# A change to a kernel

A Trainium2 kernel in raw Bass. Each change is traced through the code before it is run; then its result is given, and at the end why.

## The inputs

From the reference program:

~~~python
kernel_name = 'mk_dlrm_tower_d1_rec_r8_0f9653'
~~~

The reference program's inputs, by name, type and shape:

~~~text
dense_ctx: float32 [2048, 16]
ids: int32 [2048, 39]
tbl_0: float32 [125000, 16]
tbl_1: float32 [12500, 16]
tbl_2: float32 [1000, 16]
tbl_3: float32 [12500, 16]
tbl_4: float32 [12500, 16]
tbl_5: float32 [125000, 16]
tbl_6: float32 [125000, 16]
tbl_7: float32 [1250, 16]
tbl_8: float32 [1000, 16]
tbl_9: float32 [125000, 16]
tbl_10: float32 [1250, 16]
tbl_11: float32 [12500, 16]
tbl_12: float32 [12500, 16]
tbl_13: float32 [125000, 16]
tbl_14: float32 [1000, 16]
tbl_15: float32 [12500, 16]
tbl_16: float32 [1000, 16]
tbl_17: float32 [125000, 16]
tbl_18: float32 [1250, 16]
tbl_19: float32 [12500, 16]
tbl_20: float32 [1250, 16]
tbl_21: float32 [12500, 16]
tbl_22: float32 [1000, 16]
tbl_23: float32 [1250, 16]
tbl_24: float32 [1000, 16]
tbl_25: float32 [12500, 16]
tbl_26: float32 [125000, 16]
tbl_27: float32 [1250, 16]
tbl_28: float32 [1000, 16]
tbl_29: float32 [12500, 16]
tbl_30: float32 [125000, 16]
tbl_31: float32 [125000, 16]
tbl_32: float32 [1000, 16]
tbl_33: float32 [1250, 16]
tbl_34: float32 [1250, 16]
tbl_35: float32 [12500, 16]
tbl_36: float32 [1000, 16]
tbl_37: float32 [12500, 16]
tbl_38: float32 [125000, 16]
W_top1: float32 [272, 512]
b_top1: float32 [512]
W_top2: float32 [512, 256]
b_top2: float32 [256]
W_top3: float32 [256, 1]
L0_rec_W1: float32 [128, 39, 39]
L0_rec_b1: float32 [128]
L0_rec_W2: float32 [128, 128, 39]
L0_rec_b2: float32 [128]
~~~

## The kernel

This version passes the check below. Lines that stand in the diff are not repeated here, as marked.

~~~python
from contextlib import ExitStack
import concourse.bass as bass
from concourse import mybir
F32 = mybir.dt.float32
F32R = mybir.dt.float32r
I32 = mybir.dt.int32
ALU = mybir.AluOpType
ACT = mybir.ActivationFunctionType
AX = mybir.AxisListType
P = 128
M = 39
D = 16
S = 128
SHIFTS = (M + 1) // 2
PER = P // M
# ... lines 16 to 22 stand in the diff
RING = 5
SLOTS = QUAD * NB
ACT_BANKS = (0, 3, 5, 7)
BLOCKS = [min(BANK, M - BANK * n) for n in range(NB)]
ACT_BLOCKS = [BLOCKS[n] if n in ACT_BANKS else 0 for n in range(NB)]
DVE_BLOCKS = [0 if n in ACT_BANKS else BLOCKS[n] for n in range(NB)]
NA = sum(ACT_BLOCKS)
NF = sum(DVE_BLOCKS)
ACT_UPTO = [sum(ACT_BLOCKS[:n + 1]) for n in range(NB)]
DVE_UPTO = [sum(DVE_BLOCKS[:n + 1]) for n in range(NB)]
LEAVES = NA + 1
ADDS = 5
SETS = 4
LAG = 2
PAIR = 2 * D
QUADS = PAIR // QUAD
# ... lines 39 to 53 stand in the diff
        def sem(name):
            return ctx.enter_context(nc.semaphore(name))
        w2h = sb("w2h", [P, M * S], F32R)
        w2l = sb("w2l", [P, M * S], F32R)
        leaves = sb("leaves", [P, SETS, LEAVES, S])
        leaves_flat = leaves[:].rearrange("p a b c -> p (a b c)")
        w2f = leaves_flat[:, 0:M * S]
        w1c = sb("w1c", [P, KT, S])
        w1t = sb("w1t", [P, KT, S])
        ident = sb("ident", [P, P])
        b1c = sb("b1c", [P, 1])
# ... lines 65 to 72 stand in the diff
        x1h = sb("x1h", [P, 2, QUAD * P], F32R)
# ... lines 74 to 91 stand in the diff
        b_in = sem("b_in")
        mlp_in = sem("mlp_in")
# ... lines 94 to 106 stand in the diff
        x1_sum = sem("x1_sum")
        x1_set = sem("x1_set")
        high_set = sem("high_set")
        low_set = sem("low_set")
        z1q_set = sem("z1q_set")
        z1_set = sem("z1_set")
        bank_full = sem("bank_full")
        fma = sem("fma")
# ... lines 115 to 122 stand in the diff
        m_r1 = sem("m_r1")
        m_h2 = sem("m_h2")
# ... lines 125 to 133 stand in the diff
            if isinstance(v, int) and v <= 0:
                return
            eng.wait_ge(s, v)
        def iterations(eng, body):
            body(0, True, False)
# ... lines 139 to 148 stand in the diff
            sp.dma_start(w1t[0:KR, 1:KT, :], w1b[:, 1:KT, :]).then_inc(w1_in, 16)
            sp.dma_start(b1c[:, :], b1.rearrange("(p a) -> p a", a=1)).then_inc(b_in, 16)
            sp.dma_start(w2f, w2).then_inc(w2_in, 16)
            sp.dma_start(b2r[:, :], b2.rearrange("(a s) -> a s", a=1).broadcast_to([P, S])).then_inc(b_in, 16)
            sp.dma_start(wt1s[:, 0:2, :], wt1[0:2 * P, :].rearrange("(k p) n -> p k n", p=P)).then_inc(mlp_in, 16)
            sp.dma_start(wt1s[0:DN, 2, :], wt1[2 * P:2 * P + DN, :]).then_inc(mlp_in, 16)
            sp.dma_start(wt2s[:, :, :], wt2.rearrange("(k p) n -> p k n", p=P)).then_inc(mlp_in, 16)
# ... lines 156 to 171 stand in the diff
            pool.wait_ge(set_up, 1)
            pool.affine_select(out=ident[:, :], in_=ident[:, :], compare_op=ALU.not_equal, fill=1.0, base=0,
                               pattern=[[-1, P]], channel_multiplier=1).then_inc(set_up, 1)
            def gather(u, f0, f1):
                for f in range(f0, f1):
                    pool.indirect_dma_start(
                        out=emb[:, u, f * D:(f + 1) * D], out_offset=None, in_=tables[f],
                        in_offset=bass.IndirectOffsetOnAxis(ap=idx[:, u, f:f + 1], axis=0)).then_inc(gathered[u], 16)
            def body(it, first, last):
                for t in range(PAIR):
                    u, d = divmod(t, D)
                    ahead = 1 if d < EARLY else 2
                    blk = u + ahead
                    v = blk % 2
                    if not (last and blk > 1):
                        if d == EARLY:
                            wait(pool, idx_in[v], it, 16, 16 * (blk // 2 + 1))
                            wait(pool, x0_set, it, 2, blk - 1)
                    if d == D - 2:
                        wait(pool, z1q_set, it, QUADS, (u + 1) * 4)
                        wait(pool, z1_set, it, 2, u)
                        pool.tensor_tensor(z1q[:, u, 0:2, :], z1q[:, u, 0:2, :], z1q[:, u, 2:4, :], ALU.add).then_inc(z1h, 1)
                        wait(pool, z1h, it, 2, u + 1)
                        pool.tensor_tensor(z1q[:, u, 0, :], z1q[:, u, 0, :], z1q[:, u, 1, :], ALU.add).then_inc(z1_set, 1)
                    r = t % SETS
                    wait(pool, scaled, it, PAIR * NA, (t + 1) * NA)
                    wait(pool, fma, it, PAIR * NF, (t + 1) * NF)
                    steps = [(leaves[:, r, 0:8, :], leaves[:, r, 8:16, :]),
                             (leaves[:, r, 0:4, :], leaves[:, r, 4:8, :]),
                             (leaves[:, r, 0:2, :], leaves[:, r, 2:4, :]),
                             (leaves[:, r, 0, :], leaves[:, r, 1, :]),
                             (leaves[:, r, 0, :], leaves[:, r, 16, :])]
                    for k, (a, b) in enumerate(steps):
                        if k:
                            wait(pool, tree, it, PAIR * ADDS, t * ADDS + k)
                        pool.tensor_tensor(a, a, b, ALU.add).then_inc(tree, 1)
                    if not (last and blk > 1):
                        done = M - 15 if ahead == 2 else -15
                        gather(v, GATHERS[d] - done, GATHERS[d + 1] - done)
            pool.wait_ge(idx_in[0], 16)
            gather(0, 0, M)
            pool.wait_ge(idx_in[1], 16)
            gather(1, 0, 15)
            iterations(pool, body)
        @block.scalar
        def _(act):
            def arrange(it, u, blk):
                wait(act, gathered[u], it, 16 * M, 16 * M * (blk // 2 + 1))
# ... lines 220 to 241 stand in the diff
                act.activation(x1f[:, q % 2, :], ps[:, X1, :], ACT.Relu, bias=b1c[:, :]).then_inc(x1_set, 1)
# ... lines 243 to 260 stand in the diff
                            wait(act, bank_full, it, PAIRB, t * NB + n + 1)
                        for k in range(ACT_BLOCKS[n]):
                            a = (ACT_UPTO[n - 1] if n else 0) + k
                            m = n * BANK + k
                            slot = LEAVES - 1 if a == 0 else a - 1
                            act.activation(leaves[:, r, slot, :], ps[:, n % RING, k * S:(k + 1) * S], ACT.Copy,
                                           scale=x0[:, u, d, m:m + 1]).then_inc(scaled, 1)
                        s = (t % QUAD) * NB + n
# ... lines 269 to 320 stand in the diff
                wait(dve, bank_full, it, PAIRB, (q - 1) * SLOTS)
# ... lines 322 to 328 stand in the diff
                blk, d = divmod(t, D)
# ... lines 330 to 336 stand in the diff
                    dve.scalar_tensor_tensor(out=acc, in0=total, scalar=0.0, in1=acc, op0=ALU.max,
                                             op1=ALU.add).then_inc(x2_set, 1)
            def body(it, first, last):
                for t in range(PAIR):
                    u, d = divmod(t, D)
                    r = t % SETS
                    for n in range(NB):
                        if DVE_BLOCKS[n]:
                            wait(dve, bank_full, it, PAIRB, t * NB + n + 1)
                        for k in range(DVE_BLOCKS[n]):
                            f = (DVE_UPTO[n - 1] if n else 0) + k
                            m = n * BANK + k
                            own = leaves[:, r, LEAVES - 2 + f % 2, :]
                            start = own
                            if f == 0:
                                start = b2r[:, :]
                            elif f == 1:
                                wait(dve, scaled, it, PAIR * NA, t * NA + 1)
                            else:
                                wait(dve, fma, it, PAIR * NF, t * NF + f - 1)
                            dve.scalar_tensor_tensor(out=own, in0=ps[:, n % RING, k * S:(k + 1) * S],
                                                     scalar=x0[:, u, d, m:m + 1], in1=start,
                                                     op0=ALU.mult, op1=ALU.add).then_inc(fma, 1)
                        s = (t % QUAD) * NB + n
# ... lines 361 to 366 stand in the diff
                            multiply(it, q, (s - 5) // 3)
                        if s == 31:
                            split_x1(it, q)
# ... lines 370 to 431 stand in the diff
                            wait(pe, low_set, it, QUADS, q)
                            wait(pe, high_set, it, QUADS, q)
                        g = t * NB + n - RING
                        tt, nn = divmod(g, NB)
                        if nn in ACT_BANKS:
                            wait(pe, scaled, it, PAIR * NA, tt * NA + ACT_UPTO[nn])
                        else:
                            wait(pe, fma, it, PAIR * NF, tt * NF + DVE_UPTO[nn])
                        par, at = (t // QUAD) % 2, (t % QUAD) * P
                        hi, lo = x1h[:, par, at:at + P], x1l[:, par, at:at + P]
                        w = slice(n * BANK * S, (n * BANK + BLOCKS[n]) * S)
                        dst = ps[:, n % RING, 0:BLOCKS[n] * S]
                        pe.matmul(dst, hi, w2h[:, w], start=True, stop=False)
                        pe.matmul(dst, hi, w2l[:, w], start=False, stop=False)
# ... lines 446 to 496 stand in the diff
    from concourse.bass_utils import run_bass_kernel_spmd
    a = {k: np.asarray(v) for k, v in inputs.items()}
# ... lines 499 to 509 stand in the diff
    }
    arrays = {n: np.ascontiguousarray(x) for n, x in arrays.items()}
    nc = bacc.Bacc("TRN2", target_bir_lowering=False, num_devices=1)
# ... lines 513 to 519 stand in the diff
~~~

## The check

Each version is built for the chip and then run in the instruction-level simulator with its race detector on. The run must end, and the outputs must be finite and agree with the reference within bounds. A version can fail by a data race, a semaphore race, a deadlock, NaN or inf, wrong values, a read of memory that it has not written, or a refusal by the build. The simulator fills memory that was never written with NaN and refuses most reads of bytes that still belong to an earlier tile.

## Change 1, to the kernel above

~~~diff
--- before.py
+++ after.py
@@ -16,7 +16,10 @@
 KT = -(-SHIFTS // PER)
 KR = PER * M
 WIDE = M + SHIFTS - 1
-WINS = PER - 1 + SHIFTS
+LOW = 64
+TURNED = LOW + 1
+XR = LOW + WIDE
+USES = KT + 2
 QUAD = 4
 BANK = 4
 NB = -(-M // BANK)
@@ -39,15 +42,13 @@
 PAIRB = PAIR * NB
 EARLY = 9
 GATHERS = [(M - 15) * d // EARLY for d in range(EARLY + 1)] + [M - 15 + 15 * (d - EARLY) // (D - EARLY) for d in range(EARLY + 1, D + 1)]
-def cin_kernel(nc, tables, ids, dense_t, w1a, w1b, b1, w2, b2, wt1, bt1, wt2, bt2, wt3, out):
+def cin_kernel(nc, tables, ids, dense_t, sel, w1a, w1b, b1, w2, b2, wt1, bt1, wt2, bt2, wt3, out):
     B = ids.shape[0]
     NBLK = B // P
     ITERS = NBLK // 2
     DN = dense_t.shape[0]
     N1 = wt1.shape[1] // P
     N2 = wt2.shape[1] // P
-    CH = 512
-    NCH = B // CH
     with ExitStack() as ctx:
         def sb(name, shape, dt=F32):
             return ctx.enter_context(nc.sbuf_tensor(name, shape, dt))
@@ -65,8 +66,10 @@
         b2r = sb("b2r", [P, S])
         idx = sb("idx", [P, 2, M], I32)
         emb = sb("emb", [P, 2, M * D])
-        x0 = sb("x0", [P, 2, D, WIDE])
-        win = sb("win", [P, QUAD, WINS * M])
+        x0 = sb("x0", [P, 2, D, TURNED])
+        xs = sb("xs", [XR, QUAD * P], F32R)
+        sels = sb("sels", [XR, (KT + 1) * KR], F32R)
+        self_ = sb("self", [XR, (KT + 1) * KR])
         fac = sb("fac", [P, 2, QUAD * P])
         pair = sb("pair", [P, KT, QUAD * P])
         x1f = sb("x1f", [P, 2, QUAD * P])
@@ -74,18 +77,16 @@
         x1l = sb("x1l", [P, 2, QUAD * P], F32R)
         z1q = sb("z1q", [P, 2, QUAD, P])
         z2p = sb("z2p", [P, 2, S])
-        z1 = sb("z1", [P, NBLK, P])
-        z2 = sb("z2", [P, NBLK, S])
         wt1s = sb("wt1s", [P, 3, N1 * P])
         wt2s = sb("wt2s", [P, N1, N2 * P])
         wt3s = sb("wt3s", [P, N2])
         bt1s = sb("bt1s", [P, N1])
         bt2s = sb("bt2s", [P, N2])
-        dts = sb("dts", [DN, B])
-        yrow = pair[0:1, :, :].rearrange("p a b -> p (a b)")[:, 0:B]
-        z2t = leaves_flat[:, 0:2 * CH].rearrange("p (a c) -> p a c", a=2)
-        h1 = leaves_flat[:, 2 * CH:(2 + 2 * N1) * CH].rearrange("p (a m c) -> p a m c", a=2, m=N1)
-        h2 = leaves_flat[:, (2 + 2 * N1) * CH:(2 + 2 * N1 + 2 * N2) * CH].rearrange("p (a m c) -> p a m c", a=2, m=N2)
+        dts = sb("dts", [DN, 2, P])
+        z2t = sb("z2t", [S, P])
+        h1 = sb("h1", [P, N1, P])
+        h2 = sb("h2", [P, N2, P])
+        yrow = sb("yrow", [1, 2, P])
         ps = ctx.enter_context(nc.psum_tensor("ps", [P, 8, 512], F32))
         TR, X1 = RING, RING + 2
         w1_in = sem("w1_in")
@@ -94,13 +95,18 @@
         w2_in = sem("w2_in")
         set_up = sem("set_up")
         w1_zero = sem("w1_zero")
+        xs_zero = sem("xs_zero")
         w1_sum = sem("w1_sum")
         w2_high = sem("w2_high")
         w2_low = sem("w2_low")
         idx_in = [sem("idx_in0"), sem("idx_in1")]
         gathered = [sem("gathered0"), sem("gathered1")]
         x0_set = sem("x0_set")
-        win_set = sem("win_set")
+        sel_in = sem("sel_in")
+        sel_set = sem("sel_set")
+        dense_in = [sem("dense_in0"), sem("dense_in1")]
+        hi0_set = sem("hi0_set")
+        lo0_set = sem("lo0_set")
         turned = sem("turned")
         fac_set = sem("fac_set")
         pair_set = sem("pair_set")
@@ -115,8 +121,6 @@
         scaled = sem("scaled")
         tree = sem("tree")
         x2_set = sem("x2_set")
-        z1_out = [sem("z1_out0"), sem("z1_out1")]
-        z2_out = [sem("z2_out0"), sem("z2_out1")]
         m_turn = sem("m_turn")
         m_z2t = sem("m_z2t")
         m_h1 = sem("m_h1")
@@ -125,9 +129,9 @@
         m_r2 = sem("m_r2")
         m_y = sem("m_y")
         m_yc = sem("m_yc")
-        y_out = sem("y_out")
+        y_out = [sem("y_out0"), sem("y_out1")]
         z1h = sem("z1h")
-        MLP_LOADS = 7
+        MLP_LOADS = 6
         block = ctx.enter_context(nc.Block())
         def wait(eng, s, it, per, k):
             v = it * per + k
@@ -139,10 +143,14 @@
             with eng.Fori(1, ITERS - 1) as it:
                 body(it, False, False)
             body(ITERS - 1, False, True)
+        out_rows = out.rearrange("(k b) a -> k (b a)", b=P)
         @block.sync
         def _(sp):
             for u in range(2):
                 sp.dma_start(idx[:, u, :], ids[u * P:(u + 1) * P, :]).then_inc(idx_in[u], 16)
+            sp.dma_start(self_[:, :], sel).then_inc(sel_in, 16)
+            for u in range(2):
+                sp.dma_start(dts[:, u, :], dense_t[:, u * P:(u + 1) * P]).then_inc(dense_in[u], 16)
             sp.dma_start(w1c[0:KR, :, :], w1a).then_inc(w1_in, 16)
             sp.wait_ge(w1_zero, 1)
             sp.dma_start(w1t[M:KR, 0, :], w1b[M:KR, 0, :]).then_inc(w1_in, 16)
@@ -156,16 +164,23 @@
             sp.dma_start(wt3s[:, :], wt3).then_inc(mlp_in, 16)
             sp.dma_start(bt1s[:, :], bt1).then_inc(mlp_in, 16)
             sp.dma_start(bt2s[:, :], bt2).then_inc(mlp_in, 16)
-            sp.dma_start(dts[:, :], dense_t).then_inc(mlp_in, 16)
             def body(it, first, last):
                 for u in range(2):
+                    if not first or u == 1:
+                        blk = u - 1
+                        v = blk % 2
+                        wait(sp, m_yc, it, 2, blk + 1)
+                        sp.dma_start(out_rows[bass.ds(it * 2 + blk, 1), :], yrow[0:1, v, :]).then_inc(y_out[v], 16)
+                        if not (last and u == 1):
+                            sp.dma_start(dts[:, v, :], dense_t[:, bass.ds((it * 2 + blk + 2) * P, P)]).then_inc(dense_in[v], 16)
                     if not last:
                         wait(sp, gathered[u], it, 16 * M, 16 * M)
                         sp.dma_start(idx[:, u, :], ids[bass.ds((it * 2 + u + 2) * P, P), :]).then_inc(idx_in[u], 16)
             iterations(sp, body)
-            sp.wait_ge(m_yc, NCH)
-            sp.dma_start(out.rearrange("b a -> a b"), yrow[:, :]).then_inc(y_out, 16)
-            sp.wait_ge(y_out, 16)
+            sp.wait_ge(m_yc, NBLK)
+            sp.dma_start(out_rows[NBLK - 1:NBLK, :], yrow[0:1, 1, :]).then_inc(y_out[1], 16)
+            for u in range(2):
+                sp.wait_ge(y_out[u], 16 * ITERS)
         @block.gpsimd
         def _(pool):
             pool.memset(ident[:, :], 0.0).then_inc(set_up, 1)
@@ -220,22 +235,14 @@
                 wait(act, fma, it, PAIR * NF, (blk - 1) * D * NF)
                 src = emb[:, u, :].rearrange("p (f d) -> p d f", d=D)
                 act.copy(x0[:, u, :, 0:M], src)
-                act.copy(x0[:, u, :, M:WIDE], src[:, :, 0:WIDE - M]).then_inc(x0_set, 1)
-            def windows(it, q, i):
-                blk, quad = divmod(q, 4)
-                if i == 0:
-                    wait(act, x0_set, it, 2, blk + 1)
-                    wait(act, turned, it, QUADS * (KT + 1), q * (KT + 1))
-                x = x0[:, blk % 2, quad * QUAD + i, 0:1]
-                row = [list(e) for e in x.ap][0]
-                src = [bass.AP(tensor=x.tensor, offset=x.offset, ap=[row, [step, n], [1, M]])
-                       for step, n in ((0, PER - 1), (1, SHIFTS))]
-                act.copy(win[:, i, 0:(PER - 1) * M].rearrange("p (k i) -> p k i", i=M), src[0]).then_inc(win_set, 1)
-                act.copy(win[:, i, (PER - 1) * M:].rearrange("p (k i) -> p k i", i=M), src[1]).then_inc(win_set, 1)
+                act.copy(x0[:, u, :, M:TURNED], src[:, :, 0:TURNED - M]).then_inc(x0_set, 1)
+            def high_x0(it, q):
+                wait(act, turned, it, QUADS * USES, q * USES + 1)
+                act.copy(xs[0:WIDE, :], ps[0:WIDE, TR + q * USES % 2, :]).then_inc(hi0_set, 1)
             def factor(it, q):
-                wait(act, turned, it, QUADS * (KT + 1), q * (KT + 1) + 1)
+                wait(act, turned, it, QUADS * USES, q * USES + 2)
                 wait(act, pair_set, it, QUADS * KT, (q - 1) * KT)
-                act.copy(fac[0:KR, q % 2, :], ps[0:KR, TR, :]).then_inc(fac_set, 1)
+                act.copy(fac[0:KR, q % 2, :], ps[0:KR, TR + (q * USES + 1) % 2, :]).then_inc(fac_set, 1)
             def relu_x1(it, q):
                 wait(act, x1_sum, it, QUADS, q + 1)
                 wait(act, z1q_set, it, QUADS, q - 1)
@@ -243,18 +250,22 @@
                 wait(act, x1_set, it, QUADS, q + 1)
                 wait(act, bank_full, it, PAIRB, (q - 1) * SLOTS)
                 act.copy(x1h[:, q % 2, :], x1f[:, q % 2, :]).then_inc(high_set, 1)
-            def keep_sums(it, blk):
-                u = blk % 2
-                wait(act, z1_set, it, 2, blk + 1)
-                act.dma_start(z1[:, bass.ds(it * 2 + blk, 1), :], z1q[:, u, 0:1, :]).then_inc(z1_out[u], 16)
-                wait(act, x2_set, it, PAIR, (blk + 1) * D)
-                act.dma_start(z2[:, bass.ds(it * 2 + blk, 1), :], z2p[:, u:u + 1, :]).then_inc(z2_out[u], 16)
+            def relu_h1(it, blk):
+                wait(act, m_h1, it, 2, blk + 1)
+                for m in range(N1):
+                    act.activation(h1[:, m, :], ps[:, X1, m * P:(m + 1) * P], ACT.Relu, bias=bt1s[:, m:m + 1]).then_inc(m_r1, 1)
+            def relu_h2(it, blk):
+                wait(act, m_h2, it, 2, blk + 1)
+                for m in range(N2):
+                    act.activation(h2[:, m, :], ps[:, X1, m * P:(m + 1) * P], ACT.Relu, bias=bt2s[:, m:m + 1]).then_inc(m_r2, 1)
+            def copy_y(it, blk):
+                wait(act, m_y, it, 2, blk + 1)
+                wait(act, y_out[blk % 2], it, 16, 16 * (blk // 2))
+                act.copy(yrow[0:1, blk % 2, :], ps[0:1, X1, 0:P]).then_inc(m_yc, 1)
             def body(it, first, last):
                 for t in range(PAIR):
                     u, d = divmod(t, D)
                     r = t % SETS
-                    if d == 3 and not (first and u == 0):
-                        keep_sums(it, u - 1)
                     wait(act, x2_set, it, PAIR, t - SETS + 1)
                     for n in range(NB):
                         if ACT_BLOCKS[n]:
@@ -269,52 +280,52 @@
                         q = t // QUAD + 1
                         if d == EARLY and n == 5 and not (last and u == 1):
                             arrange(it, (u + 1) % 2, u + 1)
-                        if s in range(26, 38, 3) and not (last and q + 1 >= QUADS):
-                            windows(it, q + 1, (s - 26) // 3)
+                        if s == 34 and not (last and q + 1 >= QUADS):
+                            high_x0(it, q + 1)
+                        if not (first and u == 0):
+                            if (q % 4, s) == (2, 0):
+                                relu_h1(it, u - 1)
+                            if (q % 4, s) == (2, 4):
+                                relu_h2(it, u - 1)
+                            if (q % 4, s) == (2, 8):
+                                copy_y(it, u - 1)
                         if last and q == QUADS:
                             continue
                         if s == 2:
                             factor(it, q)
                         if s == 30:
                             relu_x1(it, q)
+            act.wait_ge(sel_in, 16)
+            act.copy(sels[:, :], self_[:, :]).then_inc(sel_set, 1)
             act.wait_ge(w2_in, 16)
             act.copy(w2h[:, :], w2f).then_inc(w2_high, 1)
+            act.wait_ge(b_in, 32)
+            act.wait_ge(xs_zero, 1)
             arrange(0, 0, 0)
-            act.wait_ge(b_in, 32)
-            for i in range(QUAD):
-                windows(0, 0, i)
+            high_x0(0, 0)
             factor(0, 0)
-            for i in range(QUAD):
-                windows(0, 1, i)
+            high_x0(0, 1)
             relu_x1(0, 0)
             act.wait_ge(w2_low, 1)
+            act.wait_ge(mlp_in, 16 * MLP_LOADS)
             iterations(act, body)
-            keep_sums(ITERS - 1, 1)
-            def relu_h2(n):
-                for m in range(N2):
-                    act.wait_ge(m_h2, n * N2 + m + 1)
-                    if n >= 2:
-                        act.wait_ge(m_y, n - 1)
-                    act.activation(h2[:, n % 2, m, :], ps[:, TR + m, :], ACT.Relu, bias=bt2s[:, m:m + 1]).then_inc(m_r2, 1)
-            for n in range(NCH):
-                for m in range(N1):
-                    act.wait_ge(m_h1, n * N1 + m + 1)
-                    if n >= 2:
-                        act.wait_ge(m_h2, (n - 1) * N2)
-                    act.activation(h1[:, n % 2, m, :], ps[:, m, :], ACT.Relu, bias=bt1s[:, m:m + 1]).then_inc(m_r1, 1)
-                if n:
-                    relu_h2(n - 1)
-            relu_h2(NCH - 1)
+            relu_h1(ITERS - 1, 1)
+            relu_h2(ITERS - 1, 1)
+            copy_y(ITERS - 1, 1)
         @block.vector
         def _(dve):
             def multiply(it, q, t):
                 rows = KR if t < KT - 1 else (SHIFTS - PER * (KT - 1)) * M
-                wait(dve, turned, it, QUADS * (KT + 1), q * (KT + 1) + t + 2)
+                wait(dve, turned, it, QUADS * USES, q * USES + t + 3)
                 if t == 0:
                     wait(dve, fac_set, it, QUADS, q + 1)
                     wait(dve, x1_sum, it, QUADS, q)
-                dve.tensor_tensor(pair[0:rows, t, :], ps[0:rows, TR + (t + 1) % 2, :], fac[0:rows, q % 2, :],
+                dve.tensor_tensor(pair[0:rows, t, :], ps[0:rows, TR + (q * USES + t + 2) % 2, :], fac[0:rows, q % 2, :],
                                   ALU.mult).then_inc(pair_set, 1)
+            def low_x0(it, q):
+                wait(dve, hi0_set, it, QUADS, q + 1)
+                dve.tensor_tensor(xs[LOW:XR, :], ps[0:WIDE, TR + q * USES % 2, :], xs[0:WIDE, :].bitcast(F32),
+                                  ALU.subtract).then_inc(lo0_set, 1)
             def split_x1(it, q):
                 blk, quad = divmod(q, 4)
                 wait(dve, high_set, it, QUADS, q + 1)
@@ -322,7 +333,7 @@
                 dve.tensor_tensor(x1l[:, q % 2, :], x1f[:, q % 2, :], x1h[:, q % 2, :].bitcast(F32),
                                   ALU.subtract).then_inc(low_set, 1)
                 if quad == 0:
-                    wait(dve, z1_out[blk % 2], it, 16, 16 * (blk // 2))
+                    wait(dve, m_h1, it, 2, blk - 1)
                 dve.tensor_reduce(z1q[:, blk % 2, quad, :], x1f[:, q % 2, :].rearrange("p (d b) -> p b d", d=QUAD),
                                   AX.X, ALU.add).then_inc(z1q_set, 1)
             def finish(it, t):
@@ -330,7 +341,7 @@
                 wait(dve, tree, it, PAIR * ADDS, (t + 1) * ADDS)
                 total, acc = leaves[:, t % SETS, 0, :], z2p[:, blk % 2, :]
                 if d == 0:
-                    wait(dve, z2_out[blk % 2], it, 16, 16 * (blk // 2))
+                    wait(dve, m_turn, it, 2, blk - 1)
                     dve.tensor_scalar(acc, total, 0.0, None, ALU.max).then_inc(x2_set, 1)
                 else:
                     wait(dve, x2_set, it, PAIR, t)
@@ -361,6 +372,10 @@
                         q = t // QUAD + 1
                         if n == 5 and not (first and t < LAG):
                             finish(it, t - LAG)
+                        if s == 35 and not (last and q + 1 >= QUADS):
+                            low_x0(it, q + 1)
+                        if (q % 4, s) == (1, 35) and not (first and u == 0):
+                            copy_z2t(it, u - 1)
                         if last and q == QUADS:
                             continue
                         if s in range(5, 5 + 3 * KT, 3):
@@ -370,62 +385,100 @@
                 if last:
                     for t in range(PAIR - LAG, PAIR):
                         finish(it, t)
+            def copy_z2t(it, blk):
+                wait(dve, m_turn, it, 2, blk + 1)
+                dve.tensor_copy(z2t[:, :], ps[:, X1, 0:P]).then_inc(m_z2t, 1)
             dve.memset(w1t[0:KR, 0, :], 0.0).then_inc(w1_zero, 1)
+            dve.memset(xs[:, :].bitcast(F32), 0.0).then_inc(xs_zero, 1)
             dve.wait_ge(w1_in, 48)
             dve.tensor_tensor(w1c[0:KR, :, :], w1c[0:KR, :, :], w1t[0:KR, :, :], ALU.add).then_inc(w1_sum, 1)
             dve.wait_ge(w2_high, 1)
             dve.tensor_tensor(w2l[:, :], w2f, w2h[:, :].bitcast(F32), ALU.subtract).then_inc(w2_low, 1)
             dve.wait_ge(b_in, 32)
+            low_x0(0, 0)
             for t in range(KT):
                 multiply(0, 0, t)
+            low_x0(0, 1)
             split_x1(0, 0)
             iterations(dve, body)
-            def copy_y(n):
-                dve.wait_ge(m_y, n + 1)
-                dve.tensor_copy(yrow[0:1, n * CH:(n + 1) * CH], ps[0:1, X1, :]).then_inc(m_yc, 1)
-            dve.wait_ge(z2_out[0], 16 * ITERS)
-            dve.wait_ge(z2_out[1], 16 * ITERS)
-            for n in range(NCH):
-                dve.wait_ge(m_turn, n + 1)
-                if n >= 2:
-                    dve.wait_ge(m_h1, (n - 1) * N1)
-                dve.tensor_copy(z2t[:, n % 2, :], ps[:, 4, :]).then_inc(m_z2t, 1)
-                if n:
-                    copy_y(n - 1)
-            copy_y(NCH - 1)
+            copy_z2t(ITERS - 1, 1)
         @block.tensor
         def _(pe):
-            def turn(it, q, g):
+            def turn(it, q):
+                blk, quad = divmod(q, 4)
+                wait(pe, x0_set, it, 2, blk + 1)
+                wait(pe, pair_set, it, QUADS * KT, q * KT - 1)
+                for i in range(QUAD):
+                    mm = pe.transpose(ps[0:TURNED, TR + q * USES % 2, i * P:(i + 1) * P], x0[:, blk % 2, quad * QUAD + i, :],
+                                      ident[:, :])
+                mm.then_inc(turned, 1)
+            def select(it, q, g):
+                rows = KR if g < KT else (SHIFTS - PER * (KT - 1)) * M
                 if g == 0:
-                    wait(pe, win_set, it, QUADS * QUAD * 2, (q + 1) * QUAD * 2)
-                if g < 2:
-                    wait(pe, pair_set, it, QUADS * KT, (q - 1) * KT + KT - 1 + g)
+                    wait(pe, lo0_set, it, QUADS, q + 1)
+                    wait(pe, pair_set, it, QUADS * KT, q * KT)
                 elif g == 2:
                     wait(pe, fac_set, it, QUADS, q + 1)
-                else:
+                elif g > 2:
                     wait(pe, pair_set, it, QUADS * KT, q * KT + g - 2)
-                first = 0 if g == 0 else PER * g - 1
-                n = min(PER, WINS - first)
-                for i in range(QUAD):
-                    mm = pe.transpose(ps[0:n * M, TR + g % 2, i * P:(i + 1) * P], win[:, i, first * M:(first + n) * M],
-                                      ident[:, :])
-                mm.then_inc(turned, 1)
+                pe.matmul(ps[0:rows, TR + (q * USES + 1 + g) % 2, :], sels[:, g * KR:g * KR + rows], xs[:, :], start=True,
+                          stop=True).then_inc(turned, 1)
             def contract(it, q, t):
                 rows = KR if t < KT - 1 else (SHIFTS - PER * (KT - 1)) * M
                 wait(pe, pair_set, it, QUADS * KT, q * KT + t + 1)
                 if t == 0:
                     wait(pe, x1_set, it, QUADS, q)
+                    if q % 4 == 2:
+                        wait(pe, m_yc, it, 2, q // 4)
                 mm = pe.matmul(ps[:, X1, :], w1c[0:rows, t, :], pair[0:rows, t, :], start=(t == 0), stop=(t == KT - 1))
                 if t == KT - 1:
                     mm.then_inc(x1_sum, 1)
+            def turn_z2(it, blk):
+                wait(pe, x2_set, it, PAIR, (blk + 1) * D)
+                wait(pe, x1_set, it, QUADS, min(blk * 4 + 6, QUADS))
+                pe.transpose(ps[:, X1, 0:P], z2p[:, blk % 2, :], ident[:, :]).then_inc(m_turn, 1)
+            def layer1(it, blk):
+                u = blk % 2
+                wait(pe, m_z2t, it, 2, blk + 1)
+                wait(pe, z1_set, it, 2, blk + 1)
+                wait(pe, dense_in[u], it, 16, 16 * (blk // 2 + 1))
+                zin = [(wt1s[:, 0, :], z1q[:, u, 0, :]), (wt1s[:, 1, :], z2t[:, :]), (wt1s[0:DN, 2, :], dts[:, u, :])]
+                for m in range(N1):
+                    for k, (w, x) in enumerate(zin):
+                        mm = pe.matmul(ps[:, X1, m * P:(m + 1) * P], w[:, m * P:(m + 1) * P], x, start=(k == 0), stop=(k == 2))
+                mm.then_inc(m_h1, 1)
+            def layer2(it, blk):
+                wait(pe, m_r1, it, 2 * N1, (blk + 1) * N1)
+                for m in range(N2):
+                    for k in range(N1):
+                        mm = pe.matmul(ps[:, X1, m * P:(m + 1) * P], wt2s[:, k, m * P:(m + 1) * P], h1[:, k, :],
+                                       start=(k == 0), stop=(k == N1 - 1))
+                mm.then_inc(m_h2, 1)
+            def layer3(it, blk):
+                wait(pe, m_r2, it, 2 * N2, (blk + 1) * N2)
+                for k in range(N2):
+                    mm = pe.matmul(ps[0:1, X1, 0:P], wt3s[:, k:k + 1], h2[:, k, :], start=(k == 0), stop=(k == N2 - 1))
+                mm.then_inc(m_y, 1)
             def body(it, first, last):
                 for t in range(PAIR):
+                    u = t // D
                     for n in range(NB):
                         s = (t % QUAD) * NB + n
                         q = t // QUAD + 1
+                        if s == 32 and not (last and q + 1 >= QUADS):
+                            turn(it, q + 1)
+                        if not (first and u == 0):
+                            if (q % 4, s) == (1, 33):
+                                turn_z2(it, u - 1)
+                            if (q % 4, s) == (1, 38):
+                                layer1(it, u - 1)
+                            if (q % 4, s) == (2, 2):
+                                layer2(it, u - 1)
+                            if (q % 4, s) == (2, 6):
+                                layer3(it, u - 1)
                         if not (last and q == QUADS):
                             if s in range(1, 1 + 3 * (KT + 1), 3):
-                                turn(it, q, (s - 1) // 3)
+                                select(it, q, (s - 1) // 3)
                             if s in range(10, 10 + 3 * KT, 3):
                                 contract(it, q, (s - 10) // 3)
                         if s == 0:
@@ -446,51 +499,21 @@
                         pe.matmul(dst, lo, w2h[:, w], start=False, stop=True).then_inc(bank_full, 1)
             pe.wait_ge(set_up, 2)
             pe.wait_ge(w1_sum, 1)
+            pe.wait_ge(sel_set, 1)
+            turn(0, 0)
             for g in range(KT + 1):
-                turn(0, 0, g)
-            for t in range(KT):
-                contract(0, 0, t)
+                select(0, 0, g)
+                if g > 1:
+                    contract(0, 0, g - 2)
+            contract(0, 0, KT - 1)
+            turn(0, 1)
             pe.wait_ge(w2_low, 1)
+            pe.wait_ge(mlp_in, 16 * MLP_LOADS)
             iterations(pe, body)
-            pe.wait_ge(x2_set, NBLK * D)
-            pe.wait_ge(mlp_in, 16 * MLP_LOADS)
-            for u in range(2):
-                pe.wait_ge(z1_out[u], 16 * ITERS)
-                pe.wait_ge(z2_out[u], 16 * ITERS)
-            def upper(n):
-                pe.wait_ge(m_r1, (n + 1) * N1)
-                for m in range(N2):
-                    if n:
-                        pe.wait_ge(m_r2, (n - 1) * N2 + m + 1)
-                    for k in range(N1):
-                        mm = pe.matmul(ps[:, TR + m, :], wt2s[:, k, m * P:(m + 1) * P], h1[:, n % 2, k, :],
-                                       start=(k == 0), stop=(k == N1 - 1))
-                    mm.then_inc(m_h2, 1)
-                pe.wait_ge(m_r2, (n + 1) * N2)
-                if n:
-                    pe.wait_ge(m_yc, n)
-                for k in range(N2):
-                    mm = pe.matmul(ps[0:1, X1, :], wt3s[:, k:k + 1], h2[:, n % 2, k, :], start=(k == 0), stop=(k == N2 - 1))
-                mm.then_inc(m_y, 1)
-            for n in range(NCH):
-                if n:
-                    pe.wait_ge(m_z2t, n)
-                for i in range(CH // P):
-                    mm = pe.transpose(ps[:, 4, i * P:(i + 1) * P], z2[:, n * (CH // P) + i, :], ident[:, :])
-                mm.then_inc(m_turn, 1)
-                pe.wait_ge(m_z2t, n + 1)
-                zin = [(wt1s[:, 0, :], z1[:, n * (CH // P):(n + 1) * (CH // P), :]),
-                       (wt1s[:, 1, :], z2t[:, n % 2, :]),
-                       (wt1s[0:DN, 2, :], dts[:, n * CH:(n + 1) * CH])]
-                for m in range(N1):
-                    if n:
-                        pe.wait_ge(m_r1, (n - 1) * N1 + m + 1)
-                    for k, (w, x) in enumerate(zin):
-                        mm = pe.matmul(ps[:, m, :], w[:, m * P:(m + 1) * P], x, start=(k == 0), stop=(k == 2))
-                    mm.then_inc(m_h1, 1)
-                if n:
-                    upper(n - 1)
-            upper(NCH - 1)
+            turn_z2(ITERS - 1, 1)
+            layer1(ITERS - 1, 1)
+            layer2(ITERS - 1, 1)
+            layer3(ITERS - 1, 1)
 def kernel(**inputs):
     import numpy as np
     import concourse.bacc as bacc
@@ -499,11 +522,14 @@
     i = np.tile(np.arange(M), PER)[:, None]
     k = (np.arange(KR) // M)[:, None] + PER * np.arange(KT)[None, :]
     j = (i + k) % M
-    i = np.broadcast_to(i, j.shape)
+    row = np.arange(XR)[:, None, None] % LOW
+    kk = np.concatenate([np.zeros((KR, 1), int), k], axis=1).T
+    sel = (row == kk[None] + i[:, 0]) * np.ones(1, np.float32)
     w1 = a["L0_rec_W1"].transpose(1, 2, 0)
     arrays = {f"tbl_{f}": a[f"tbl_{f}"] for f in range(M)}
     arrays |= {
-        "ids": a["ids"], "dense_t": a["dense_ctx"].T, "w1a": w1[i, j], "w1b": w1[j, i], "b1": a["L0_rec_b1"],
+        "ids": a["ids"], "dense_t": a["dense_ctx"].T, "sel": sel.reshape(XR, -1),
+        "w1a": w1[i, j], "w1b": w1[j, i], "b1": a["L0_rec_b1"],
         "w2": a["L0_rec_W2"].transpose(1, 2, 0).reshape(S, M * S), "b2": a["L0_rec_b2"],
         "wt1": a["W_top1"], "bt1": a["b_top1"].reshape(-1, P).T, "wt2": a["W_top2"],
         "bt2": a["b_top2"].reshape(-1, P).T, "wt3": a["W_top3"].reshape(-1, P).T,
@@ -513,7 +539,7 @@
     ap = {n: nc.dram_tensor(n, x.shape, mybir.dt.from_np(x.dtype), kind="ExternalInput").ap() for n, x in arrays.items()}
     out = nc.dram_tensor("y", (a["ids"].shape[0], 1), F32, kind="ExternalOutput").ap()
     tables = [ap[f"tbl_{f}"] for f in range(M)]
-    cin_kernel(nc, tables, *(ap[n] for n in ("ids", "dense_t", "w1a", "w1b", "b1", "w2", "b2", "wt1", "bt1", "wt2",
+    cin_kernel(nc, tables, *(ap[n] for n in ("ids", "dense_t", "sel", "w1a", "w1b", "b1", "w2", "b2", "wt1", "bt1", "wt2",
                                              "bt2", "wt3")), out)
     r = run_bass_kernel_spmd(nc, [arrays], core_ids=[0])
     return r.results[0]["y"]
~~~

### Trace

**Step 1. Hunks in order.** Constants: M=39, SHIFTS=20, PER=3, KT=7, KR=117, WIDE=58, LOW=64, TURNED=65, XR=122, USES=9, NB=10, QUADS=8, TR=5, X1=7.
- `win` goes; `xs`, `sels`, `self_` come. `x0` widens to 65.
- `z1`, `z2`, `dts` and the scratch views of `leaves_flat`/`pair` become per-block buffers `z2t`, `h1`, `h2`, `yrow`, `dts[DN,2,P]`.
- Semaphores: `win_set`, `z1_out`, `z2_out` go; `xs_zero`, `sel_in`, `sel_set`, `dense_in`, `hi0_set`, `lo0_set` come; `y_out` is doubled.
- SP: loads sel and dense, stores each block's y in the loop.
- ACT: `high_x0`, changed `factor`, in-loop `relu_h1/h2/copy_y`.
- DVE: `low_x0`, `copy_z2t`, new waits in `split_x1` and `finish`.
- PE: `turn`, `select`, `turn_z2`, three layers in bank 7; prologue and tail rewritten.
- Host: `sel`.

**Step 2. Host selector.** `kk` is (8,117): row 0 zero, rows 1..7 the shifts. `row` is 0..63, then 0..57. Column (g,r) selects xs row `kk+i` and row 64 above it. The last group keeps 78 rows, so shift at most 19, index at most 57. Rows 58..63 get weight 0 in all used columns and hold the memset's zeros. The product is float32, reshaped to [122,936]; `sels` is 8·117=936. Without `broadcast_to`, `w1[i,j]` still broadcasts (117,1) with (117,7). Values agree.

**Step 3. High/low split.** `xs[0:58]` is the rounded copy, `xs[64:122]` is `ps - xs[0:58]`. A 0/1 selector sums both, reconstructing x0 closely. The subtract takes one PSUM and one SBUF input, so the two-PSUM-input and two-SBUF-quadrant warnings do not apply. Output starts at partition 64 with 58 rows. `x0[...,39:65]` takes `src[:,:,0:26]`, so all 65 transposed columns are written.

**Step 4. Turned counts and banks.** Each q makes 1+8=9 increments. `high_x0` waits 9q+1, `factor` 9q+2 (g=0), `multiply(t)` 9q+t+3 (g=t+1). Banks: turn at q%2, g at (q+1+g)%2, multiply at (q+t)%2, which is g=t+1's bank. Reuse: turn(q) takes the bank of t=5 of q-1 and waits `q * KT - 1`. g=0 takes the bank of t=6 and waits `q * KT`. g=1 takes the turned bank, released through `lo0_set`. g=2 takes g=0's, released by `fac_set`. g=3 waits t=0, g=7 waits t=4. At q=8,9 parity matches the next trip's 0,1. No read meets a write.

**Step 5. Is `xs` overwritten while `select` reads it?** `high_x0(q+1)` waits on turn(q+1), issued at s=32 after the last select at s=22. The Trainium skill's TensorE page says matmuls complete in program order, so that count covers the reads. `low_x0` follows `hi0_set`. The initial memset is covered by `act.wait_ge(xs_zero, 1)`.

**Step 6. Did removing `windows` lose x0 ordering?** The wait on `x0_set` left ACT. ACT's `scale=x0` for a new block waits `bank_full`, whose PE instruction follows `wait(pe, x0_set, it, 2, blk + 1)` in `turn`. DVE has the same path. Now PE reads x0: can `arrange` overwrite it? It waits `fma` for all of block blk-2; those follow `bank_full` matmuls issued after that block's turns. Ordered.

**Step 7. Bank 7.** At q=1: contracts end at s=28, relu_x1 at ACT s=30, `turn_z2` at s=33 waits `x1_set` 8it+2, which is relu_x1(1). At q=5, 8it+6. Tail: min(10,8)=8. `layer1` waits `m_z2t`; `layer2` waits all N1 relus; `layer3` all N2; contract t=0 at q=2/6 waits `m_yc` 2it / 2it+1, the blocks 2it-1 and 2it. Each reader is finished before the next writer. Each accumulation group closes before the next start in the bank; clearing bits leaves finished data alone.

**Step 8. Small buffers.** `z2p`: finish d=0 of block B waits `m_turn` B-1, block B-2 turned. `z1q`: waits `m_h1` B-1, and layer1 waited `z1_set`. With q=8 blk=2 gives 2it+1, met at q=5. `h1`, `h2`, `z2t` are rewritten only after a later PE increment following the previous read. `dts[v]` is reloaded after `m_yc`; layer1 wants 16·(blk//2+1) plus 16it: blk=-1 gives 16it, the load for block 2it-1. `yrow`: `y_out` 16(it-1) for blk=-1, 16it for blk=0; one transfer outstanding each.

**Step 9. SP.** Trip 0: only u=1 stores block 0. Trip 1, u=0: block 1 out, block 3 in. Last trip: u=0 loads NBLK-1, u=1 loads nothing. Then the final row; both `y_out` reach 16·ITERS. `mlp_in` has six loads left, matching 6. `out_rows[ds,1]` and `yrow[0:1,v,:]` are both [1,128].

**Step 10. Cycles of waiting?** SP now waits `m_yc` before loading idx. Pool wants it at t=9 and 25; `copy_y` comes at t=4 and 20. PE s=2 wants ACT s=0; ACT s=4 wants PE s=2; PE s=6 wants ACT s=4; ACT s=8 wants PE s=6; PE s=10 wants ACT s=8. ACT's banks at n=0,3,5,7 were issued by PE before each point. DVE s=35 wants ACT s=34, which wants PE s=32, and PE s=33 wants ACT s=30. PE s=38 then wants DVE s=35. turn(4) at t=11 wants `arrange` at t=9. All backward.

**Step 11. Prologue.** ACT: sels, w2h, arrange, high_x0(0), factor, high_x0(1), relu. PE: turn(0), selects with contracts, turn(1). DVE: low(0), seven multiplies, low(1), split. turn(1) waits pair_set 6; relu follows. `copy_z2t` is defined before `iterations` is called. No cycle. The mlp loads are waited by ACT and PE.

**Step 12. Build rules.** Space: win (13.7 KB) and the z1/z2 arrays leave, about 10 KB of xs/sels/self_/x0 growth enters; no trouble. Open point: `xs` is memset through `bitcast(F32)` and then read as F32R, and the stationary slices have 117 columns (78 in the last), some at odd offsets. The Trainium skill does not say that either is refused. Element alignment holds, as 468g bytes is a multiple of 4.

**Step 13. Weighing.** No ordering, count, shape or value fault was found. The riskiest new access is bank 7's sharing between the tower and contract, closed by `wait(pe, m_yc, it, 2, q // 4)` with `wait(pe, x1_set, ...)` in `turn_z2`. The remaining risk is a builder rule on F32R operands. The forecast is a pass.

Verdict before the run: it passes the check (chance of passing: 84 in 100).

### Result

The version passed the check.

## Why change 1 passed

A near version deadlocked:

~~~text
DeadlockException: Deadlock detected!
simulate(): machine quiescent with 14 timeline(s) still parked — deadlock:
  The program has branches, so an instruction said to be still to come may never run.
  Core 0: PE is stuck at I-18698 (Matmult, kernel.py:439): x1_set (Sem125) is 64 and must be >= 66. Everything found on this core that adds to it has run; ACT I-5044 (Activation, kernel.py:249) is the last in program order.
  Core 0: ACT is stuck at I-5148 (Activation, kernel.py:256): m_h1 (Sem137) is 15 and must be >
~~~

From that version to this one:

~~~diff
--- before.py
+++ after.py
@@ -436,5 +436,5 @@
             def turn_z2(it, blk):
                 wait(pe, x2_set, it, PAIR, (blk + 1) * D)
-                wait(pe, x1_set, it, QUADS, blk * 4 + 6)
+                wait(pe, x1_set, it, QUADS, min(blk * 4 + 6, QUADS))
                 pe.transpose(ps[:, X1, 0:P], z2p[:, blk % 2, :], ident[:, :]).then_inc(m_turn, 1)
             def layer1(it, blk):
~~~

The weakest place is the drained tail. `turn_z2` writes bank `X1` and must follow the last `relu_x1` that reads it. Inside the loop `blk` is -1 or 0, so `blk * 4 + 6` asks for 2 or 6 beyond `it * QUADS`; both come from ReLUs already ahead of it. After the loop, `turn_z2(ITERS - 1, 1)` would ask for 10, but `if last and q == QUADS: continue` skips the next pair's ReLU, so each pair supplies eight `x1_set` increments in all.

The near message fixes the numbers: `x1_set` is 64 and must be >= 66. With ITERS = 8, 7·8 + 10 = 66, against 64 increments in total. PE parks at `turn_z2`, so the tail's `layer1` never runs; ACT waits on `m_h1` at 15, in the tail's `relu_h1`. `min(blk * 4 + 6, QUADS)` makes the target 56 + 8 = 64, exactly the last ReLU's count, and changes neither loop value.

The rule comes from the code and the message: a wait's target must not exceed the increments that will run. Elsewhere `m_yc` guards the next `contract`, and each tower layer waits for the previous reader of the bank.

The trace in hindsight. Step 7 decided it: it computed "Tail: min(10,8)=8" and named the wait in `turn_z2`. It did not say that an unclamped target could never be met, which the near run shows. Recounted: nine `turned` increments per quad, `pair_set` target 7q-1 for `turn`, six `mlp_in` loads, and `y_out` reaching 16·ITERS all hold. Step 12 left open whether the builder takes the bitcast memset of `xs` and the 117-column F32R slices; the pass settles that for the build and simulator, while a chip run is not run.

To carry over. When per-block work moves into a pipelined loop and its last block runs again after the loop, recompute each wait target with the tail's arguments and compare it with the total increments, since the loop's look-ahead work is skipped there.
